# A change to a kernel

A Trainium2 kernel in raw Bass. Each change is traced through the code before it is run; then its result is given, and at the end why.

## The inputs

The reference program's inputs, by name, type and shape:

~~~text
x: float32 [8, 128, 256]
ctx_512: float32 [8, 128, 64]
L0_attn_Wq: float32 [256, 256]
L0_attn_bq: float32 [256]
L0_attn_Wk: float32 [256, 256]
L0_attn_bk: float32 [256]
L0_attn_Wv: float32 [256, 256]
L0_attn_bv: float32 [256]
L0_attn_Wo: float32 [256, 256]
L0_attn_bo: float32 [256]
L0_ffn_gate_w: float32 [8, 256]
L0_ffn_W: float32 [256, 256]
L0_ffn_atoms: float32 [64, 2048]
L0_ffn_expert_atom_weights: float32 [8, 64]
L0_ffn_importance: float32 [8, 2048]
L0_ffn_mask_idx: int32 [2048]
L1_attn_Wq: float32 [256, 256]
L1_attn_Wk: float32 [64, 256]
L1_attn_Wv: float32 [64, 256]
L1_attn_Wo: float32 [256, 256]
L1_xattn_Wq: float32 [256, 256]
L1_xattn_Wkv_expand: float32 [512, 64]
L1_xattn_Wout: float32 [256, 256]
L1_ffn_gate_w: float32 [256, 32]
L1_ffn_w_gate: float32 [32, 256, 176]
L1_ffn_w_up: float32 [32, 256, 176]
L1_ffn_w_down: float32 [32, 176, 256]
L1_ffn_sw_gate: float32 [256, 352]
L1_ffn_sw_up: float32 [256, 352]
L1_ffn_sw_down: float32 [352, 256]
~~~

## The kernel

This version passes the check below. Parts that the changes do not touch are left out, as marked.

~~~python
from contextlib import ExitStack
import numpy as np
import concourse.bass as bass
from concourse import mybir
F32 = mybir.dt.float32
F32R = mybir.dt.float32r
BF16 = mybir.dt.bfloat16
I32 = mybir.dt.int32
U32 = mybir.dt.uint32
ALU = mybir.AluOpType
ACT = mybir.ActivationFunctionType
AX = mybir.AxisListType
B, S, D = 8, 128, 256
KT = D // 128
CTX = 64
EPS = 1e-5
MASKED = -1e30
E0, ATOMS, NS = 8, 64, 2048
E1, TOP, MI = 32, 6, 176
GROUPS, TOP_GROUPS = 4, 2
UNITS = E1 + 2
MH = MI // 2
EQ = 4
LOW = 18
ENTRIES = B * TOP
PART = 6
SHARE = 2
SROWS = 128 // SHARE
SUBS = (ENTRIES * S + E1 * (SROWS - 1)) // SROWS
SLOTS = -(-SUBS // SHARE) + 3 & ~3
GROUPS_OF_SUBS = SLOTS * SHARE // 128 + (SLOTS * SHARE % 128 > 0)
COL = 32
class Cfg:
    def __init__(self, name, wide, causal, scale, own_kv, project, rope, bias, out):
        self.name, self.causal, self.scale = name, causal, scale
        self.wide = wide
        self.own_kv, self.project, self.rope, self.bias, self.out = own_kv, project, rope, bias, out
        self.pairs = 2 if wide else 4
        self.d = 16 if wide else 8
        self.heads = 16 if wide else 32
        self.maxima = 4 if wide else 8
    def values(self, vaug):
        if self.wide:
            return vaug[:, 0:16 * COL].rearrange("p (h r) -> p h r", r=COL)[:, :, 0:self.d + 1]
        halves = vaug[:, 0:2 * (4 * COL + COL // 2)].rearrange("p (s z) -> p s z", s=2)
        return halves[:, :, 0:4 * COL].rearrange("p s (m r) -> p s m r", r=COL)[:, :, :, 0:self.d + 1]
    def kv_heads(self, v):
        if self.wide:
            return v.rearrange("p (h e) -> p h e", e=self.d)
        return v.rearrange("p (s m e) -> p s m e", s=2, e=self.d)
    def stationary(self, vaug, kv):
        at = kv * COL if self.wide else kv // 4 * (4 * COL + COL // 2) + kv % 4 * COL - kv // 4 * (COL // 2)
        return vaug[:, at:at + COL]
ATTN0 = Cfg("a0", True, True, 0.25, True, True, False, True, True)
CROSS0 = Cfg("x0", False, False, 8.0 ** -0.5, False, False, False, False, False)
ATTN1 = Cfg("a1", False, True, 8.0 ** -0.5, True, True, True, False, True)
CROSS1 = Cfg("x1", True, True, 0.25, False, True, False, False, True)
def wait_apart(T, eng, sem, value):
    eng.wait_ge(sem, value)
    eng.sem_inc(T.passed, 1)
class Stage:
    def __init__(self, nc, prefix):
        self.nc, self.prefix, self.sems = nc, prefix, []
    def sem(self, name):
        self.sems.append(self.nc.alloc_semaphore(f"{self.prefix}_{name}"))
        return self.sems[-1]
    def __enter__(self):
        return self
    def __exit__(self, *failed):
        if not failed[0]:
            self.nc.clear_and_free_semaphores(self.sems)
            self.nc.all_engine_barrier()
def attention(nc, cfgs, T, F):
    first_cfg = cfgs[0]
    V = B * len(cfgs)
    own = [cfgs[v // B] for v in range(V)]
    n = [cfg.pairs for cfg in own]
    before = [sum(n[:v]) for v in range(V + 1)]
    def has(v):
        return 0 <= v < V
    def hosted(w):
        return max([n[v] for v in (w, w + 1) if has(v)] or [n[0] if w < 0 else n[-1]])
    def nth(v, kind):
        return sum(kind(own[u]) for u in range(v + 1))
    projected = lambda cfg: cfg.project
    projected_v = lambda cfg: cfg in (ATTN0, CROSS1)
# ... lines 87 to 90 left out
    with Stage(nc, first_cfg.name) as stage, ExitStack() as ctx:
        sem = stage.sem
        xt_done = sem("xt_done")
        xt_copied = sem("xt_copied")
        proj_done = sem("proj_done")
        vproj_done = sem("vproj_done")
        staged = sem("staged")
        pads_cleared = sem("pads_cleared")
        t2_done = sem("t2_done")
        q_ready = sem("q_ready")
        k_ready = sem("k_ready")
        v_ready = sem("v_ready")
        v_cleared = sem("v_cleared")
        v_ones = sem("v_ones")
        s_done = sem("s_done")
        max_done = sem("max_done")
        nm_hi = sem("nm_hi")
        nm_split = sem("nm_split")
        nmt_done = sem("nmt_done")
        nm_copied = sem("nm_copied")
        st_done = sem("st_done")
        exp_done = sem("exp_done")
        pv_done = sem("pv_done")
        pvs_copied = sem("pvs_copied")
        pvt_done = sem("pvt_done")
        rec_done = sem("rec_done")
        att_ready = sem("att_ready")
        at_done = sem("at_done")
        at_copied = sem("at_copied")
        out_done = sem("out_done")
        bias_done = sem("bias_done")
        res_done = sem("res_done")
        stat_done = sem("stat_done")
        aggr_done = sem("aggr_done")
        var_done = sem("var_done")
        rstd_done = sem("rstd_done")
        ln_done = sem("ln_done")
        placed = sem("placed")
        rope_a = sem("rope_a")
        block = ctx.enter_context(nc.Block())
        PA, PB, M, PV = T.PA, T.PB, T.M, T.PV
        SB, STB = T.SB, T.STB
        def s_pair(w, c):
            nxt, soon = w + 1, w + 2
            if c == hosted(w) - 1 and has(soon):
                return soon, 0
            if has(nxt) and c + 1 < n[nxt]:
                return nxt, c + 1
            return None
        def t_pair(w, c):
            return (w, c) if has(w) and c < n[w] else None
        def previous(w, c):
            if c == 0:
                return t_pair(w - 1, hosted(w - 1) - 1)
            return t_pair(w, c - 1)
        def vaug(v):
            return (T.vaug_wide if own[v].wide else T.vaug)[v % 3]
        if first_cfg is ATTN0:
            @block.sync
            def _(sp):
                sp.wait_ge(T.low_cleared, 1)
                T.low_count = load_units(T.arrays, T, range(LOW), sp, T.low_loaded)
        @block.tensor
        def _(pe):
            def transpose_x(m):
                if not (has(m) and own[m].project):
                    return
                if m > 0:
                    pe.wait_ge(q_ready, m)
                    pe.wait_ge(v_ready, m)
                if m >= B:
                    pe.wait_ge(ln_done, m - B + 1)
                pe.sem_inc(T.passed, 1)
                for j in range(KT):
                    last = pe.transpose(PA[:, j * 128:(j + 1) * 128], T.x_all[:, m % B, j * 128:(j + 1) * 128], T.ident[:])
                if not own[m].own_kv:
                    last = pe.transpose(PA[0:CTX, 256:384], T.c_all[:, m % B, :], T.ident[:])
                last.then_inc(xt_done, 1)
            def project(m):
                if not (has(m) and own[m].project):
                    return
                cfg = own[m]
# ... lines 173 to 175 left out
                x = [T.xT[:, j * 128:(j + 1) * 128] for j in range(KT)]
                if cfg is ATTN1:
                    for out, w in ((PA[:, 0:320], T.a1_wqkv[:, :, 0:320]), (PB[:, 0:64], T.a1_wqkv[:, :, 320:384])):
                        for j in range(KT):
                            last = pe.matmul(out, x[j], w[:, j, :], start=(j == 0), stop=(j == KT - 1))
                    last.then_inc(proj_done, 1)
                    return
                wq = T.a0_wqk if cfg is ATTN0 else T.x1_wq
                for a in range(2):
                    for j in range(KT):
                        pe.matmul(PA[:, a * 128:(a + 1) * 128], wq[:, j, a * 128:(a + 1) * 128], x[j], start=(j == 0), stop=(j == KT - 1))
                for a in range(2):
                    if cfg is ATTN0:
                        for j in range(KT):
                            last = pe.matmul(PB[:, a * 128:(a + 1) * 128], T.a0_wqk[:, j, 256 + a * 128:256 + (a + 1) * 128], x[j],
                                             start=(j == 0), stop=(j == KT - 1))
                    else:
                        last = pe.matmul(PB[:, a * 128:(a + 1) * 128], T.x1_wkv[0:CTX, a * 128:(a + 1) * 128], T.xT[0:CTX, 256:384],
                                         start=True, stop=True)
                last.then_inc(proj_done, 1)
            def project_v(m):
                if not (has(m) and projected_v(own[m])):
                    return
                pe.wait_ge(q_ready, m + 1)
                if own[m] is ATTN0:
                    for j in range(KT):
                        last = pe.matmul(PA[:, 0:256], T.xT[:, j * 128:(j + 1) * 128], T.a0_wv[:, j, :], start=(j == 0), stop=(j == KT - 1))
                else:
                    last = pe.matmul(PA[:, 0:256], T.xT[0:CTX, 256:384], T.x1_wkv[0:CTX, 256:512], start=True, stop=True)
                last.then_inc(vproj_done, 1)
            def transpose_qk(m):
                if not (has(m) and narrow(own[m])):
                    return
                pe.wait_ge(staged, nth(m, narrow))
                if own[m].project:
                    pe.wait_ge(v_ready, m + 1)
                else:
                    if m > 0:
                        pe.wait_ge(q_ready, m)
                        pe.wait_ge(v_ready, m)
                    if m >= 2:
                        pe.wait_ge(nm_copied, m - 1)
                pe.sem_inc(T.passed, 1)
                for g in range(4):
                    pe.transpose(PA[:, g * 128:(g + 1) * 128], T.qs[m % 2][:, g, :], T.ident[:])
                pe.transpose(PB[:, 0:128], T.qs[m % 2][:, 4, :], T.ident[:]).then_inc(t2_done, 1)
            def scores(v, c, u, r):
                j = 2 * (c % 2) + u
                rows = slice(32 * j, 32 * j + 32)
                first = r == 0 and not own[v].causal
                bank = SB[u][:, r * 256:(r + 1) * 256]
                if own[v].wide:
                    q, k = T.qT[v % 3][rows, r * 128:(r + 1) * 128], T.kk[v % 3][rows, r * 256:(r + 1) * 256]
                else:
                    g = 2 * (c // 2) + r
                    q, k = T.qT[v % 3][rows, g * 128:(g + 1) * 128], T.kk[v % 3][rows, 0:256]
                return pe.matmul(bank, q, k, start=first, stop=r == 1, skip_group_check=True)
            def scores_t(v, c, u, r, e):
                j = 2 * (c % 2) + u
                rows = slice(32 * j, 32 * j + 32)
                if own[v].wide:
                    at = 2 * r + e
                    pe.matmul(STB[u][:, at * 128:(at + 1) * 128], T.kk[v % 3][rows, at * 128:(at + 1) * 128],
                              T.qT[v % 3][rows, r * 128:(r + 1) * 128], start=(at == 0 and not own[v].causal), stop=False, skip_group_check=True)
                elif r == 0 and e == 0:
                    kind = c // 2
                    pe.matmul(STB[u][:, :], T.kk[v % 3][rows, kind * 128:(kind + 1) * 128], T.qT[v % 3][rows, :],
                              start=not own[v].causal, stop=False, skip_group_check=True)
            def subtract_max(v, c, u, slot):
                j = 2 * (c % 2) + u
                rows = slice(32 * j, 32 * j + 32)
                which = slot if own[v].wide else 4 + 2 * slot + c // 2
                return pe.matmul(STB[u][:, slot * 128:(slot + 1) * 128], T.sel[rows, which, :], T.nm1[rows, :],
                                 start=False, stop=slot == 3, skip_group_check=True)
            def fill(w, c):
                s, t = s_pair(w, c), t_pair(w, c)
                if s:
                    v, i = s
                    p = before[v] + i
                    if i == 0:
                        pe.wait_ge(q_ready, v + 1)
                        pe.wait_ge(k_ready, v + 1)
                    for u in range(2):
                        if p > 0:
                            pe.wait_ge(max_done, 2 * (p - 1) + u + 1)
                        if own[v].causal:
                            pe.matmul(SB[u][:, :], T.ident_bf[:], T.mask_qk[:], start=True, stop=False, skip_group_check=True)
                if t:
                    v, i = t
                    p = before[v] + i
                    if i == 0:
                        pe.wait_ge(nm_copied, v + 1)
                    for u in range(2):
                        if p > 0:
                            pe.wait_ge(exp_done, 2 * (p - 1) + u + 1)
                        if own[v].causal:
                            pe.matmul(STB[u][:, :], T.ident_bf[:], T.mask_kq[:], start=True, stop=False, skip_group_check=True)
                for r in range(2):
                    if s:
                        for u in range(2):
                            last = scores(*s, u, r)
                            if r == 1:
                                last.then_inc(s_done, 1)
                    if t:
                        for e in range(2):
                            for u in range(2):
                                scores_t(*t, u, r, e)
                if t:
                    for slot in range(4):
                        for u in range(2):
                            last = subtract_max(*t, u, slot)
                            if slot == 3:
                                last.then_inc(st_done, 1)
            def transpose_maxima(m):
                if not has(m):
                    return
                pe.wait_ge(nm_split, m + 1)
                pe.wait_ge(k_ready, min(m + 2, V))
                pe.transpose(PB[:, 0:128], T.nm[:, :].bitcast(F32), T.ident[:]).then_inc(nmt_done, 1)
            def values(pair):
                if not pair:
                    return
                v, c = pair
                cfg, t = own[v], before[v] + c
                pe.wait_ge(exp_done, 2 * t + 2)
                if c == 0:
                    pe.wait_ge(v_ready, v + 1)
                    if v > 0:
                        pe.wait_ge(att_ready, v)
                for r in range(2):
                    for x in range(4):
                        if cfg.wide:
                            u, kv, slot, first = x // 2, 8 * r + 4 * c + x, 2 * r + x % 2, c == 0 and r == 0
                            quarter, at = kv % 4, kv // 4
                        else:
                            u, kv, slot, first = r, 4 * (c % 2) + 2 * r + c // 2, x, c == 0 and r == 0
                            quarter, at = x, kv % 4
                        last = pe.matmul(PV[quarter * COL:(quarter + 1) * COL, at * 128:(at + 1) * 128], cfg.stationary(vaug(v), kv),
                                         T.pt[2 * (t % 2) + u][:, slot * 128:(slot + 1) * 128], start=first, stop=c == n[v] - 1, skip_group_check=True)
                last.then_inc(pv_done, 1)
            def transpose_pv(m):
                if not has(m):
                    return
                wait_apart(T, pe, pvs_copied, m + 1)
                for j in range(4):
                    last = pe.transpose(PV[:, j * 128:(j + 1) * 128], T.pvs[:, j * 128:(j + 1) * 128], T.ident[:])
                last.then_inc(pvt_done, 1)
            def transpose_att(m):
                if not (has(m) and own[m].out):
                    return
                pe.wait_ge(att_ready, m + 1)
                if m > 0:
                    pe.wait_ge(res_done, m)
                for j in range(KT):
                    last = pe.transpose(M[:, j * 128:(j + 1) * 128], T.att[:, j * 128:(j + 1) * 128], T.ident[:])
                last.then_inc(at_done, 1)
            def project_out(m):
                if not (has(m) and own[m].out):
                    return
                pe.wait_ge(at_copied, nth(m, with_out))
                for j in range(KT):
                    last = pe.matmul(M[:, 0:256], T.atT[:, j * 128:(j + 1) * 128], T.wo[own[m].name][:, j, :],
                                     start=(j == 0), stop=(j == KT - 1))
                last.then_inc(out_done, 1)
            for w, c, count in hosts:
                fill(w, c)
                if count == 2 and c == 0:
                    project(w + 2)
                    transpose_qk(w + 2)
# ... lines 345 to 361 left out
                elif c == 2:
                    values(previous(w, c))
                    transpose_att(w - 1)
                    project_out(w - 1)
                else:
                    values(previous(w, c))
                    transpose_maxima(w + 1)
                    transpose_x(w + 3)
        @block.scalar
        def _(act):
            def copy_xt(m):
                if not (has(m) and own[m].project):
                    return
                act.wait_ge(xt_done, nth(m, projected))
                last = act.activation(T.xT[:, 0:256], PA[:, 0:256], ACT.Copy)
                if not own[m].own_kv:
                    last = act.activation(T.xT[0:CTX, 256:384], PA[0:CTX, 256:384], ACT.Copy)
                last.then_inc(xt_copied, 1)
            def copy_q(m, wide):
                if not has(m) or own[m] is ATTN0 or own[m].wide != wide:
                    return
                if wide:
                    act.wait_ge(proj_done, nth(m, projected))
                else:
                    act.wait_ge(t2_done, nth(m, narrow))
                width = 256 if wide else 512
                act.activation(T.qT[m % 3][:, 0:width], PA[:, 0:width], ACT.Copy).then_inc(q_ready, 1)
            def copy_v(m, cfgs):
                if not has(m) or own[m] not in cfgs:
                    return
                if m % B < 3:
                    act.wait_ge(v_ones, 6)
                if own[m] is CROSS1:
                    act.wait_ge(vproj_done, nth(m, projected_v))
                    v = PA[:, 0:256]
                elif own[m] is ATTN1:
                    act.wait_ge(proj_done, nth(m, projected))
                    v = PB[:, 0:64]
                else:
                    if m % B >= 3:
                        act.wait_ge(pv_done, before[m - 2])
                    v = T.c_all[:, m % B, :]
                act.activation(own[m].values(vaug(m))[..., 0:own[m].d], own[m].kv_heads(v), ACT.Copy).then_inc(v_ready, 1)
            def exponentials(pair):
                if not pair:
                    return
                v, c = pair
                t = before[v] + c
                if t >= 2:
                    act.wait_ge(pv_done, t - 1)
                for u in range(2):
                    act.wait_ge(st_done, 2 * t + u + 1)
                    act.activation(T.pt[2 * (t % 2) + u][:, :], STB[u][:, :], ACT.Exp, scale=own[v].scale).then_inc(exp_done, 1)
            def copy_pv(m):
                if not has(m):
                    return
                act.wait_ge(pv_done, before[m + 1])
                act.activation(T.pvs[:, :], PV[:, :], ACT.Copy).then_inc(pvs_copied, 1)
            def copy_maxima(m):
                if not has(m):
                    return
                act.wait_ge(nmt_done, m + 1)
                act.activation(T.nm1[:, :], PB[:, 0:128], ACT.Copy).then_inc(nm_copied, 1)
            def copy_att(m):
                if not (has(m) and own[m].out):
                    return
                act.wait_ge(at_done, nth(m, with_out))
                act.activation(T.atT[:], M[:, 0:256], ACT.Copy).then_inc(at_copied, 1)
            for w, c, count in hosts:
                exponentials(t_pair(w, c))
                if count == 2 and c == 0:
                    copy_q(w + 2, True)
                    copy_q(w + 2, False)
                    copy_pv(w - 1)
                    copy_v(w + 2, (ATTN1, CROSS0, CROSS1))
                elif count == 2:
                    copy_maxima(w + 1)
                    copy_xt(w + 3)
                    copy_att(w - 1)
                elif c == 0:
                    copy_pv(w - 1)
                    copy_v(w + 2, (ATTN1, CROSS0))
                    copy_q(w + 2, True)
                elif c == 1:
                    copy_q(w + 2, False)
                    copy_v(w + 2, (CROSS1,))
                elif c == 2:
                    copy_att(w - 1)
                else:
                    copy_maxima(w + 1)
                    copy_xt(w + 3)
        @block.vector
        def _(dve):
            def rope(m):
                if not has(m) or own[m] is not ATTN1:
                    return
                d = own[m].d
# ... lines 459 to 475 left out
            def queries(m):
                if not has(m) or own[m] is not ATTN0:
                    return
                dve.wait_ge(proj_done, m + 1)
                dve.tensor_tensor(T.qT[m % 3][:, 0:256].rearrange("p (a q) -> p a q", a=2), PA[:, 0:256].rearrange("p (a q) -> p a q", a=2),
                                  T.b_q[:].unsqueeze(2).broadcast_to([128, 2, 128]), ALU.add).then_inc(q_ready, 1)
            def keys(m, wide):
                if not has(m) or own[m].wide != wide:
                    return
                if not wide:
                    dve.wait_ge(t2_done, nth(m, narrow))
                    dve.tensor_tensor(T.kk[m % 3][:, 0:256].rearrange("p (e k) -> p e k", e=2), PB[:, 0:128].unsqueeze(1).broadcast_to([128, 2, 128]),
                                      T.kinds[:, 2:4].unsqueeze(2).broadcast_to([128, 2, 128]), ALU.mult).then_inc(k_ready, 1)
                    return
                dve.wait_ge(proj_done, nth(m, projected))
                out = T.kk[m % 3][:, :].rearrange("p (a e k) -> p a e k", a=2, e=2)
                k = PB[:, 0:256].rearrange("p (a k) -> p a k", a=2)
                if own[m] is ATTN0:
                    for e in range(2):
                        last = dve.scalar_tensor_tensor(out[:, :, e, :], k, T.kinds[:, e:e + 1], T.b_k[:, e, :].unsqueeze(2).broadcast_to([128, 2, 128]),
                                                        ALU.mult, ALU.add)
                    last.then_inc(k_ready, 1)
                else:
                    shape = [128, 2, 2, 128]
                    dve.tensor_tensor(out, k.unsqueeze(2).broadcast_to(shape), T.kinds[:, 0:2].unsqueeze(1).unsqueeze(3).broadcast_to(shape),
                                      ALU.mult).then_inc(k_ready, 1)
            def value_rows(m):
                if not has(m) or own[m] is not ATTN0:
                    return
                if m < 3:
                    dve.wait_ge(v_ones, 6)
                dve.wait_ge(vproj_done, m + 1)
                dve.tensor_tensor(own[m].values(vaug(m))[..., 0:own[m].d], own[m].kv_heads(PA[:, 0:256]), own[m].kv_heads(T.b_v[:]), ALU.add).then_inc(v_ready, 1)
            def maxima(pair):
                if not pair:
                    return
                v, c = pair
                for u in range(2):
                    dve.wait_ge(s_done, 2 * (before[v] + c) + u + 1)
                    at = 4 * (c // 2)
                    dve.tensor_reduce(T.nmf[v % 2][:, 2 * (c % 2) + u, at:at + 4], SB[u][:, :].rearrange("p (h k) -> p h k", h=4),
                                      AX.X, ALU.max, negate=True).then_inc(max_done, 1)
            def split_maxima(m):
                if not has(m):
                    return
                heads = own[m].maxima
                nm = T.nm[:, :].rearrange("p (j r) -> p j r", j=4)
                dve.wait_ge(max_done, 2 * before[m + 1])
                if m > 0:
                    dve.wait_ge(nmt_done, m)
                dve.tensor_copy(nm[:, :, 0:heads], T.nmf[m % 2][:, :, 0:heads]).then_inc(nm_hi, 1)
                dve.wait_ge(nm_hi, m + 1)
                dve.tensor_tensor(nm[:, :, heads:2 * heads], T.nmf[m % 2][:, :, 0:heads], nm[:, :, 0:heads].bitcast(F32), ALU.subtract).then_inc(nm_split, 1)
            def normalise(m):
# ... lines 530 to 533 left out
                if own[m].wide:
# ... lines 535 to 537 left out
                    shape = [128, 16, d]
                else:
                    pv = PV[:, :].rearrange("p (h s e) -> p h s e", s=2, e=COL // 2)
                    att = T.att[:, :].rearrange("p (s h e) -> p h s e", s=2, e=d)
# ... lines 542 to 545 left out
                if m > 0:
                    if own[m - 1].out:
                        dve.wait_ge(at_done, nth(m - 1, with_out))
                    else:
                        dve.wait_ge(res_done, m)
                dve.tensor_tensor(att, pv[..., 0:d], rec.unsqueeze(len(shape) - 1).broadcast_to(shape), ALU.mult).then_inc(att_ready, 1)
            def residual(m):
# ... lines 553 to 557 left out
                if own[m].out:
# ... lines 559 to 562 left out
                    dve.wait_ge(out_done, nth(m, with_out))
                    dve.tensor_tensor(T.res[:], M[:, 0:256], x, ALU.add).then_inc(res_done, 1)
                else:
                    dve.wait_ge(att_ready, m + 1)
                    dve.tensor_tensor(T.res[:], T.att[:], x, ALU.add).then_inc(res_done, 1)
                dve.wait_ge(res_done, m + 1)
                dve.bn_stats(T.stats[:], T.res[:]).then_inc(stat_done, 1)
                wait_apart(T, dve, stat_done, m + 1)
# ... lines 571 to 573 left out
            def norm(m):
                if not has(m):
                    return
                dve.wait_ge(rstd_done, m + 1)
                dve.tensor_scalar(T.x_all[:, m % B, :], T.res[:], T.mv[:, 0:1], T.rstd[:], ALU.subtract, ALU.mult).then_inc(ln_done, 1)
            for w, c, count in hosts:
# ... lines 580 to 582 left out
                if c == 0:
                    norm(w - 2)
                    rope(w + 2)
                    queries(w + 2)
                    keys(w + 2, True)
                if count == 2 and c == 0:
                    keys(w + 2, False)
                    value_rows(w + 2)
                    normalise(w - 1)
                if count == 4 and c == 1:
                    normalise(w - 1)
                    keys(w + 2, False)
                    value_rows(w + 2)
                if c == count - 1:
                    residual(w - 1)
            if first_cfg is ATTN0:
                dve.wait_ge(T.later_loaded, T.later_count)
                dve.tensor_copy(T.before_bf[:], T.before[:])
# ... lines 601 to 603 left out
            def stage_qk(m):
                if not has(m) or own[m] is not CROSS0:
                    return
                pool.wait_ge(ln_done, m - B + 1)
                if m - B >= 2:
                    pool.wait_ge(t2_done, m - B - 1)
                out = T.qs[m % 2][:, 0:4, :].rearrange("p g (j z) -> p g j z", z=32)
                x = T.x_all[:, m % B, :].rearrange("p (j e g d) -> p g j e d", j=4, e=2, g=4)
                for e in range(2):
                    pool.tensor_copy(out[:, :, :, 8 * e:8 * e + 8], x[:, :, :, e, :])
                pool.tensor_copy(T.qs[m % 2][:, 4, :].rearrange("p (j z) -> p j z", z=32)[:, :, 0:16],
                                 T.c_all[:, m % B, :].rearrange("p (j z) -> p j z", z=16)).then_inc(staged, 1)
            def rstd(m):
                if not has(m):
                    return
                pool.wait_ge(var_done, m + 1)
                if m > 0:
                    pool.wait_ge(ln_done, m)
                pool.tensor_tensor(T.rstd[:], T.vare[:], T.half[:], ALU.pow).then_inc(rstd_done, 1)
            def place_entries(t):
                if not (has(t) and first_cfg is ATTN0):
                    return
                if t > 0:
                    wait_apart(T, pool, placed, t * 16)
                pool.indirect_dma_start(F.table[:, :], bass.IndirectOffsetOnAxis(ap=F.pos[:, t:t + 1], axis=0),
                                        F.sum8[:, t, :], None).then_inc(placed, 16)
# ... lines 630 to 649 left out
    def __init__(self, nc, start, end):
        self.nc, self.at, self.end = nc, start, end
    def __call__(self, name, shape, dt=F32):
        size = int(np.prod(shape[1:])) * (2 if dt == BF16 else 4)
        size = (size + 31) // 32 * 32
        assert self.at + size <= self.end, f"{name} does not fit: {self.at + size} > {self.end}"
        t = self.nc.alloc_sbuf_tensor_at(name, list(shape), dt, offset=self.at)
        self.at += size
        return t
class Tensors:
    pass
def flat(x_all, t):
    return x_all[:, bass.ds(t, 1), :].rearrange("p a c -> p (a c)")
def ktiles(w):
    return w.rearrange("(k p) n -> p k n", p=128)
def broadcast(v):
    return v.rearrange("(a n) -> a n", a=1).broadcast_to([128, v.shape[0]])
def load_first(nc, a, T, F, banks):
# ... lines 668 to 684 left out
    ST = NS // 128
    with Stage(nc, "m") as stage, ExitStack() as ctx:
# ... lines 687 to 715 left out
        def _(eng):
            eng.wait_ge(v, 1)
            eng.activation(F.eaw[:], F.eaw[:], ACT.Exp, bias=F.eawmax[:], accum_out=F.eawsum[:]).then_inc(act, 1)
            eng.activation(F.imp[:], F.imp[:], ACT.Exp, scale=-1.0).then_inc(act, 1)
        @block.tensor
        def _(pe):
# ... lines 722 to 736 left out
        def _(dve):
# ... lines 738 to 743 left out
            def equal_places(t):
                if t == 0:
                    dve.wait_ge(columns_ready, 1)
                if t >= EQ:
                    dve.wait_ge(eq_used, t - EQ + 1)
                dve.tensor_scalar(F.eq[t % EQ][:], F.idx_row[:], F.col_f[:, t:t + 1], None, ALU.is_equal).then_inc(eq_ready, 1)
            dve.tensor_reduce(F.eawmax[:], F.eaw[:], AX.X, ALU.max, negate=True).then_inc(v, 1)
            dve.wait_ge(act, 1)
            dve.reciprocal(F.eawsum[:], F.eawsum[:]).then_inc(v, 1)
# ... lines 753 to 795 left out
        def _(pool):
            pool.memset(T.wd[64:128, UNITS - LOW:, :, :].rearrange("p u j n -> p (u j n)"), 0.0).then_inc(T.low_cleared, 1)
def ffn0(nc, T, F, banks):
    STEPS = 11
    with Stage(nc, "f0") as stage, ExitStack() as ctx:
# ... lines 801 to 818 left out
        def _(sp):
            for j in range(KT):
                sp.dma_start(F.m_re[:, j, :], F.table[j * 128 * 256:(j + 1) * 128 * 256, :]
                             .rearrange("(p r) e -> p (r e)", p=128)).then_inc(back, 16)
        @block.tensor
        def _(pe):
            def transpose_x(t):
                if t > 0:
                    pe.wait_ge(xt_copied, t)
                for j in range(KT):
                    last = pe.transpose(tr[:, j * 128:(j + 1) * 128], T.x_all[:, t, j * 128:(j + 1) * 128], T.ident[:])
                last.then_inc(xt_done, 1)
# ... lines 831 to 851 left out
        def _(act):
            act.wait_ge(back, 16 * KT)
            act.activation(F.m[:, 0, :, :], F.m_re[:, 0, :].rearrange("p (r e) -> p e r", e=E0), ACT.Copy).then_inc(m_ready, 1)
            for t in range(B):
                act.wait_ge(xt_done, t + 1)
                if t >= 2:
                    act.wait_ge(pair_done, 4 * t - 4)
                act.activation(F.xT[t % 2][:], tr[:, 0:256], ACT.Copy).then_inc(xt_copied, 1)
                act.wait_ge(step, t * STEPS + 3)
                act.activation(F.wexp[:], F.wdiff[:], ACT.Exp).then_inc(weight_exp, 1)
        @block.gpsimd
        def _(pool):
            for t in range(B):
                pool.wait_ge(var_done, t + 1)
                pool.tensor_tensor(T.rstd[:], T.vare[:], T.half[:], ALU.pow).then_inc(rstd_done, 1)
# ... lines 867 to 871 left out
                def after(k):
                    dve.wait_ge(step, t * STEPS + k)
# ... lines 874 to 920 left out
def route(nc, a, T, G, banks):
    with Stage(nc, "r") as stage, ExitStack() as ctx:
# ... lines 923 to 926 left out
        exp_done = sem("exp_done")
# ... lines 928 to 948 left out
            def add_share(t):
                if t == 0:
                    pool.wait_ge(x_stored, 16)
                pool.wait_ge(share_ready, t + 1)
                pool.tensor_tensor(T.x_all[:, t, :], T.x_all[:, t, :], G.share[t % 2][:], ALU.add).then_inc(shared, 1)
# ... lines 954 to 962 left out
        def _(sp):
            sp.dma_start(G.x_rows.rearrange("(t p) c -> p t c", p=128), T.x_all[:]).then_inc(x_stored, 16)
            sp.wait_ge(T.high_cleared, 1)
            T.high_count = load_units(a, T, range(LOW, UNITS), sp, T.high_loaded)
            sp.wait_ge(x_stored, 16)
        @block.tensor
        def _(pe):
# ... lines 970 to 981 left out
            def gate_up(v):
                if v >= 2:
                    pe.wait_ge(sil_ready, v - 1)
                for j in range(KT):
                    last = pe.matmul(gu[v % 2][:, 0:2 * MI], G.xT[:, v // 2, j * 128:(j + 1) * 128], T.wgu[:, v % 2, j, :],
                                     start=(j == 0), stop=(j == KT - 1))
                last.then_inc(gu_done, 1)
            def transpose_h(v):
                pe.wait_ge(h_ready, v + 1)
                if v >= 2:
                    pe.wait_ge(ht_ready, v - 1)
                for j in range(2):
                    last = pe.transpose(tr[v % 2][0:MH, j * 128:(j + 1) * 128], G.h[v % 2][:, j * MH:(j + 1) * MH], T.ident[:])
                last.then_inc(tr_done, 1)
            def down(v):
                pe.wait_ge(ht_ready, v + 1)
                t = v // 2
                if v % 2 == 0 and t >= 2:
                    pe.wait_ge(share_ready, t - 1)
                for j in range(2):
                    last = pe.matmul(share[t % 2][:, 0:D], G.hT[v % 2][:, j * 128:(j + 1) * 128], T.wd[:, UNITS - 1 - v % 2, j, :],
                                     start=(v % 2 == 0 and j == 0), stop=(v % 2 == 1 and j == 1))
                if v % 2 == 1:
                    last.then_inc(down_done, 1)
            def rank():
                pe.wait_ge(chosen_ready, 1)
                pe.matmul(table[:, 0:B * E1], T.before_bf[:], G.chosen_bf[:], start=True, stop=True)
                pe.matmul(table[:, B * E1:2 * B * E1], T.ones_bf[:], G.chosen_bf[:], start=True, stop=True).then_inc(ranked, 1)
            def collect(part):
                pe.wait_ge(onehot_ready, part + 1)
                for c in range(PART):
                    last = pe.matmul(logits[:, 0:2 * SLOTS], G.row_hot[:, part % 2, c, :],
                                     G.slot_hot[:, part % 2, c, :, :].rearrange("p a s -> p (a s)"),
                                     start=(part == 0 and c == 0), stop=(part == ENTRIES // PART - 1 and c == PART - 1))
                last.then_inc(placed, 1)
# ... lines 1017 to 1036 left out
        def _(act):
# ... lines 1038 to 1040 left out
            act.wait_ge(logits_done, 1)
            act.activation(G.score[:], logits[:, 0:B * E1], ACT.Exp, scale=-1.0).then_inc(exp_done, 1)
            def silu(v):
                act.wait_ge(gu_done, v + 1)
                if v >= 2:
                    act.wait_ge(h_ready, v - 1)
                act.activation(G.sil[v % 2][:], gu[v % 2][:, 0:MI], ACT.Silu)
                act.activation(G.up[v % 2][:], gu[v % 2][:, MI:2 * MI], ACT.Copy).then_inc(sil_ready, 1)
# ... lines 1049 to 1064 left out
        def _(dve):
            done = 0
            def then(ins):
                nonlocal done
                done += 1
                ins.then_inc(step, 1)
                dve.wait_ge(step, done)
            for par in range(2):
                dve.memset(G.hT[par][64:128, :], 0.0).then_inc(padded, 1)
            dve.wait_ge(exp_done, 1)
            then(dve.tensor_scalar(G.score[:], G.score[:], 1.0, None, ALU.add))
            then(dve.reciprocal(G.score[:], G.score[:]))
# ... lines 1077 to 1161 left out
def load_units(a, T, units, eng, sem):
    lo, hi = max(units.start - 2, 0), units.stop - 2
    at, end = lo + 2, hi + 2
# ... lines 1165 to 1171 left out
    for j in range(KT):
        rows = slice(j * 128, (j + 1) * 128)
        eng.dma_start(T.wgu[:, at:end, j, 0:MI], a["L1_ffn_w_gate"][lo:hi, rows, :].rearrange("e p m -> p e m")).then_inc(sem, 16)
        eng.dma_start(T.wgu[:, at:end, j, MI:2 * MI], a["L1_ffn_w_up"][lo:hi, rows, :].rearrange("e p m -> p e m")).then_inc(sem, 16)
    for e in range(lo, hi):
        eng.dma_start(T.wd[0:MH, UNITS - 3 - e, :, :], a["L1_ffn_w_down"][e].rearrange("(j p) n -> p j n", p=MH)).then_inc(sem, 16)
    return 16 * count
def experts(nc, a, T, G, banks):
    with Stage(nc, "e") as stage, ExitStack() as ctx:
# ... lines 1181 to 1196 left out
        def in_order(step):
            for c in range(-5, SLOTS + 1):
                step(c)
        def has(n):
            return 0 <= n < SLOTS
        def landed(n, back=0):
            return (n // 4 + 1 - back) * 16
        @block.gpsimd
        def _(pool):
            def step(c):
                n = c + 5
                if has(n):
                    if n >= 4:
                        pool.wait_ge(xt_done, n - 3)
                    pool.indirect_dma_start(G.xg[n % 4][:], None, G.x_rows[:, :],
                                            bass.IndirectOffsetOnAxis(ap=G.x_row[:, n:n + 1], axis=0)).then_inc(gathered[n % 4], 16)
                n = c
                if has(n):
                    pool.wait_ge(out_ready, n + 1)
                    pool.indirect_dma_start(G.out_rows[:, :], bass.IndirectOffsetOnAxis(ap=G.out_row[:, n:n + 1], axis=0),
                                            G.og[n % 4][:], None).then_inc(scattered[n % 4], 16)
# ... lines 1218 to 1223 left out
            def load_unit(n):
                if has(n):
                    unit[n] = pe.value_load(G.unit[0:1, SHARE * n:SHARE * n + 1], min_val=0, max_val=UNITS - 1)
# ... lines 1227 to 1275 left out
        def _(act):
            def step(c):
# ... lines 1278 to 1287 left out
                if has(n):
                    if n >= 2:
                        act.wait_ge(gu_done, n - 1)
                    act.activation(G.wgu[n % 2][:], T.wgu[:, bass.ds(unit, 1), :, :].rearrange("p a k n -> p (a k) n"), ACT.Copy).then_inc(wgu_ready, 1)
                n = c + 1
                if has(n):
# ... lines 1294 to 1299 left out
        def _(dve):
            def step(c):
# ... lines 1302 to 1312 left out
                if has(n):
                    if n >= 2:
                        dve.wait_ge(down_done, n - 1)
                    unit = dve.value_load(G.unit[0:1, SHARE * n + 1:SHARE * n + 2], min_val=0, max_val=UNITS - 1)
                    dve.tensor_copy(G.wd[n % 2][:], T.wd[:, bass.ds(unit * -1 + (UNITS - 1), 1), :, :].rearrange("p a k n -> p (a k) n")).then_inc(wd_ready, 1)
            dve.wait_ge(T.low_loaded, T.low_count)
            dve.wait_ge(T.high_loaded, T.high_count)
# ... lines 1320 to 1332 left out
        def _(act):
            for t in range(1, B, 2):
                act.dma_start(G.y[:, t, :, :], entries[t]).then_inc(loaded[t], 16)
        @block.gpsimd
        def _(pool):
            pool.wait_ge(res, sums + B + 1)
            pool.tensor_tensor(G.rstd[:], G.vare[:], T.half[:, 0:1].broadcast_to([128, B]), ALU.pow).then_inc(rstd_done, 1)
        @block.sync
        def _(sp):
            for t in range(0, B, 2):
                sp.dma_start(G.y[:, t, :, :], entries[t]).then_inc(loaded[t], 16)
            for t in range(B):
                sp.wait_ge(res, sums + B + 1 + t + 1)
                sp.dma_start(out[t, :, :], T.x_all[:, t, :]).then_inc(stored, 16)
            sp.wait_ge(stored, 16 * B)
# ... lines 1348 to 1372 left out
def store(nc, T, out):
    with ExitStack() as c2:
        st = c2.enter_context(nc.semaphore("st"))
        block = c2.enter_context(nc.Block())
        @block.sync
        def _(sp):
            sp.wait_ge(T.low_loaded, T.low_count)
            sp.dma_start(out.rearrange("b p c -> p b c"), T.x_all[:]).then_inc(st, 16)
            sp.wait_ge(st, 16)
STAGES = ("x0", "f0", "x1", "f1")
def decoder(nc, a, out):
    with ExitStack() as ctx:
        T, F, G = Tensors(), Tensors(), Tensors()
        banks = [ctx.enter_context(nc.psum_tensor(f"bank{i}", [128, 512], F32)) for i in range(8)]
        T.SB, T.STB, T.PV, T.PA, T.PB, T.M = banks[0:2], banks[2:4], banks[4], banks[5], banks[6], banks[7]
# ... lines 1388 to 1392 left out
        T.wgu = units("wgu", [128, UNITS, KT, 2 * MI])
        middle = units.at
        T.wd = units("wd", [128, UNITS, 2, D])
        T.x_all = keep("x_all", [128, B, D])
        T.ident = keep("ident", [128, 128])
        T.half = keep("half", [128, 1])
        T.iota = keep("iota", [128, E1])
        T.lower = keep("lower", [128, GROUPS * GROUPS])
        T.row, T.columns_bf = keep("row", [128, 2]), keep("columns_bf", [128, 128], BF16)
        T.spare = keep("spare", [128, SLOTS])
        T.before_bf, T.ones_bf = keep("before_bf", [128, 128], BF16), keep("ones_bf", [128, 128], BF16)
        T.f1_gate = keep("f1_gate", [128, KT, E1])
        T.rstd, T.vare = keep("rstd", [128, 1]), keep("vare", [128, 1])
        T.stats, T.mv = keep("stats", [128, 6]), keep("mv", [128, 2])
# ... lines 1407 to 1415 left out
        keep.at = onehots_end = max(keep.at, onehots.at)
# ... lines 1417 to 1421 left out
        G.before, G.tied = keep("g_before", [128, B, GROUPS, GROUPS]), keep("g_tied", [128, B, GROUPS, GROUPS])
# ... lines 1423 to 1431 left out
        G.unit = keep("g_unit", [1, SLOTS * SHARE], I32)
# ... lines 1433 to 1437 left out
        slot = Memory(nc, first, behind + B * TOP * E1 * 2)
# ... lines 1439 to 1444 left out
        G.x_rows = nc.dram_tensor("x_rows", [B * S, D], F32).ap()
        G.out_rows = nc.dram_tensor("out_rows", [(ENTRIES + SLOTS) * 128, D], F32).ap()
# ... lines 1447 to 1449 left out
        at = Memory(nc, shared_start, shared_end)
        T.before, T.columns = early("before", [128, 128]), early("columns", [128, 128])
        T.masks, T.kinds, T.rope = early("masks", [128, 256]), early("kinds", [128, 4]), early("rope", [128, 16])
        T.rounds, T.sel = early("rounds", [128, 12]), early("sel", [128, 12, 128], F32R)
        T.c_all = early("c_all", [128, B, CTX])
        T.ident_bf = early("ident_bf", [128, 128], BF16)
        T.mask_qk, T.mask_kq = early("mask_qk", [128, 512], BF16), early("mask_kq", [128, 512], BF16)
        T.b_q, T.b_kk, T.b_k, T.b_v, T.b_o = early("b_q", [128, 2]), early("b_kk", [128, 2]), early("b_k", [128, 2, 2]), early("b_v", [128, 256]), early("b_o", [128, 256])
        T.a0_wqk, T.a0_wv, T.a0_wo = early("a0_wqk", [128, KT, 512]), early("a0_wv", [128, KT, 256]), early("a0_wo", [128, KT, 256])
        T.a1_wqkv, T.a1_wo = early("a1_wqkv", [128, KT, 384]), early("a1_wo", [128, KT, 256])
        T.x1_wq, T.x1_wkv, T.x1_wo = early("x1_wq", [128, KT, 256]), early("x1_wkv", [CTX, 512]), early("x1_wo", [128, KT, 256])
        T.wo = {"a0": T.a0_wo, "a1": T.a1_wo, "x1": T.x1_wo}
        T.f0_wg = early("f0_wg", [128, KT, 264])
        T.nm, T.nmf = at("nm", [128, 128], F32R), [at(f"nmf{i}", [128, 4, 8]) for i in range(2)]
        ff = Memory(nc, at.at, shared_end)
        T.qT, T.kk = ([at(f"{n}{i}", [128, 512]) for i in range(3)] for n in ("qT", "kk"))
        T.nm1 = at("nm1", [128, 128], F32R)
        T.qs = [at(f"qs{i}", [128, 5, 128]) for i in range(2)]
        T.pt = [at(f"pt{i}", [128, 512]) for i in range(4)]
        T.vaug_wide = [at(f"vaug_wide{i}", [128, 16 * COL]) for i in range(3)]
        T.vaug = [at(f"vaug{i}", [128, 2 * (4 * COL + COL // 2)]) for i in range(3)]
        T.pvs = at("pvs", [128, 512])
        T.xT = at("xT", [128, 384])
        T.att, T.atT, T.rec, T.res, T.xb = at("att", [128, D]), at("atT", [128, D]), at("rec", [128, 32]), at("res", [128, D]), at("xb", [128, D])
        T.rope_a, T.rope_b = at("rope_a", [128, 320]), at("rope_b", [128, 320])
        T.arrays = a
        ST = NS // 128
        F.table = nc.dram_tensor("sparse_table", [D * D, E0], F32).ap()
        F.m, F.m_re = ff("f_m", [128, KT, E0, D]), ff("f_m_re", [128, KT, D * E0])
        own = Memory(nc, ff.at, shared_end)
# ... lines 1480 to 1490 left out
        T.passed, T.later_loaded, T.low_loaded, T.low_cleared, T.high_loaded, T.high_cleared = (
            ctx.enter_context(nc.semaphore(n)) for n in ("passed", "later_loaded", "low_loaded", "low_cleared", "high_loaded", "high_cleared"))
# ... lines 1493 to 1524 left out
TRANSPOSED = ("L0_attn_Wq", "L0_attn_Wk", "L0_attn_Wv", "L0_attn_Wo", "L1_attn_Wk", "L1_attn_Wv", "L1_attn_Wo",
              "L1_xattn_Wq", "L1_xattn_Wkv_expand", "L1_xattn_Wout", "L0_ffn_W", "L0_ffn_gate_w")
def layout(inputs):
    a = {k: np.asarray(v) for k, v in inputs.items()}
    for name in TRANSPOSED:
        a[name] = a[name].T
    a["L1_attn_Wq"] = a["L1_attn_Wq"].reshape(8, 4, 8, D).transpose(1, 0, 2, 3).reshape(D, D).T
    for name in ("L0_attn_bq", "L0_attn_bk"):
        a[name] = a[name].reshape(2, 128).T
    a["importance"] = a.pop("L0_ffn_importance").reshape(E0, NS // 128, 128).transpose(2, 1, 0).reshape(128, -1)
    a["mask_idx_columns"] = a["L0_ffn_mask_idx"].reshape(NS // 128, 128).T
    a = {k: np.ascontiguousarray(v) for k, v in a.items()}
    a.update(constants())
    return a
def kernel(**inputs):
    import concourse.bacc as bacc
    from concourse.bass_utils import run_bass_kernel_spmd
    nc = bacc.Bacc("TRN2", target_bir_lowering=False, num_devices=1)
    arrays = {f"in_{k}": v for k, v in layout(inputs).items()}
    aps = {k[3:]: nc.dram_tensor(k, v.shape, mybir.dt.from_np(v.dtype), kind="ExternalInput").ap() for k, v in arrays.items()}
    out = nc.dram_tensor("out", (B, S, D), F32, kind="ExternalOutput").ap()
    decoder(nc, aps, out)
    return run_bass_kernel_spmd(nc, [arrays], core_ids=[0]).results[0]["out"]
~~~

## The check

Each version is built for the chip and then run in the instruction-level simulator with its race detector on. The run must end, and the outputs must be finite and agree with the reference within bounds. A version can fail by a data race, a semaphore race, a deadlock, NaN or inf, wrong values, a read of memory that it has not written, or a refusal by the build. The simulator fills memory that was never written with NaN and refuses most reads of bytes that still belong to an earlier tile.

## Change 1, to the kernel above

~~~diff
--- before.py
+++ after.py
@@ -129,7 +129,14 @@
         rope_a = sem("rope_a")
         block = ctx.enter_context(nc.Block())
         PA, PB, M, PV = T.PA, T.PB, T.M, T.PV
-        SB, STB = T.SB, T.STB
+        SB = T.SB
+        def st_bank(v, c, u):
+            if own[v] is not CROSS0:
+                return T.STB[u]
+            return [*T.STB, M][(2 * (before[v] + c) + u) % 3] if v > B else T.STB[u]
+        def emptied(v, c, u):
+            unit = 2 * (before[v] + c) + u
+            return unit - 2 if own[v] is CROSS0 and v > B + 1 else unit - 1
         def s_pair(w, c):
             nxt, soon = w + 1, w + 2
             if c == hosted(w) - 1 and has(soon):
@@ -235,17 +242,17 @@
                 rows = slice(32 * j, 32 * j + 32)
                 if own[v].wide:
                     at = 2 * r + e
-                    pe.matmul(STB[u][:, at * 128:(at + 1) * 128], T.kk[v % 3][rows, at * 128:(at + 1) * 128],
+                    pe.matmul(st_bank(v, c, u)[:, at * 128:(at + 1) * 128], T.kk[v % 3][rows, at * 128:(at + 1) * 128],
                               T.qT[v % 3][rows, r * 128:(r + 1) * 128], start=(at == 0 and not own[v].causal), stop=False, skip_group_check=True)
                 elif r == 0 and e == 0:
                     kind = c // 2
-                    pe.matmul(STB[u][:, :], T.kk[v % 3][rows, kind * 128:(kind + 1) * 128], T.qT[v % 3][rows, :],
+                    pe.matmul(st_bank(v, c, u)[:, :], T.kk[v % 3][rows, kind * 128:(kind + 1) * 128], T.qT[v % 3][rows, :],
                               start=not own[v].causal, stop=False, skip_group_check=True)
             def subtract_max(v, c, u, slot):
                 j = 2 * (c % 2) + u
                 rows = slice(32 * j, 32 * j + 32)
                 which = slot if own[v].wide else 4 + 2 * slot + c // 2
-                return pe.matmul(STB[u][:, slot * 128:(slot + 1) * 128], T.sel[rows, which, :], T.nm1[rows, :],
+                return pe.matmul(st_bank(v, c, u)[:, slot * 128:(slot + 1) * 128], T.sel[rows, which, :], T.nm1[rows, :],
                                  start=False, stop=slot == 3, skip_group_check=True)
             def fill(w, c):
                 s, t = s_pair(w, c), t_pair(w, c)
@@ -265,11 +272,13 @@
                     p = before[v] + i
                     if i == 0:
                         pe.wait_ge(nm_copied, v + 1)
+                    if own[v] is CROSS0 and v == B + 1 and i == 0:
+                        pe.wait_ge(res_done, B)
                     for u in range(2):
                         if p > 0:
-                            pe.wait_ge(exp_done, 2 * (p - 1) + u + 1)
+                            pe.wait_ge(exp_done, emptied(v, i, u))
                         if own[v].causal:
-                            pe.matmul(STB[u][:, :], T.ident_bf[:], T.mask_kq[:], start=True, stop=False, skip_group_check=True)
+                            pe.matmul(st_bank(v, i, u)[:, :], T.ident_bf[:], T.mask_kq[:], start=True, stop=False, skip_group_check=True)
                 for r in range(2):
                     if s:
                         for u in range(2):
@@ -411,7 +420,7 @@
                     act.wait_ge(pv_done, t - 1)
                 for u in range(2):
                     act.wait_ge(st_done, 2 * t + u + 1)
-                    act.activation(T.pt[2 * (t % 2) + u][:, :], STB[u][:, :], ACT.Exp, scale=own[v].scale).then_inc(exp_done, 1)
+                    act.activation(T.pt[2 * (t % 2) + u][:, :], st_bank(v, c, u)[:, :], ACT.Exp, scale=own[v].scale).then_inc(exp_done, 1)
             def copy_pv(m):
                 if not has(m):
                     return
~~~

### Trace

1. The diff, in order.
 - Hunk 1: `STB` is no longer a local name. `st_bank(v, c, u)` chooses a PSUM bank: for CROSS0 with `v > B`, a rota of three, `[*T.STB, M]`, indexed by unit number; otherwise `T.STB[u]`. `emptied` gives the `exp_done` count to wait for: unit-1, or unit-2 for CROSS0 with `v > B + 1`.
 - Hunk 2: `scores_t` and `subtract_max` write `st_bank(v, c, u)`.
 - Hunk 3: `fill` gains a `res_done >= B` wait at v = 9, i = 0, and the `exp_done` wait takes `emptied`. The mask matmul follows the bank.
 - Hunk 4: the Exp on ScalarE reads `st_bank(v, c, u)`.

2. Numbers. The calls to `attention` are left out; `stage_qk` uses `m - B` for CROSS0 and ATTN0 starts a stage, so the traced stage is ATTN0 for v = 0..7 (2 pairs each) and CROSS0 for v = 8..15 (4 pairs each). Then `before[8]` = 16, `before[9]` = 20, `before[10]` = 24, `before[15]` = 44. A unit is 2*(before[v]+c)+u. For ATTN0, ATTN1 and CROSS1 both helpers return the old bank and the old value, since 2*(p-1)+u+1 = 2p+u-1 = unit-1.

3. First entry into the rota. The last pair of v = 8 is p = 19, units 38 and 39, on STB[0] and STB[1]. For v = 9, c = 0, unit 40 has 40 % 3 = 1, STB[1], and unit 41 has 41 % 3 = 2, M. Is unit 40 allowed to overwrite STB[1] while Exp of unit 39 reads it? For u = 0 the wait is 39, which covers units 0..38 only, so this would be short by one. But CROSS0 is not causal, so no matmul stands between the two waits: the u loop next runs `pe.wait_ge(exp_done, emptied(v, i, u))` with u = 1, value 40, before any `scores_t`. Forty Exps cover unit 39. The second wait closes it.

4. The rest of v = 9: c = 1, p = 21, units 42 (STB[0]) and 43 (STB[1]). The larger wait is 42, so units 0..41 are read out. The same holds for c = 2 and c = 3: every earlier unit is done.

5. The relaxed waits. v = 10, c = 0: p = 24, units 48 (STB[0]) and 49 (STB[1]). The waits are 46 and 47; the larger covers units 0..46. The previous holders are 45 (45 % 3 = 0) and 46 (46 % 3 = 1), both covered. Unit 47 may still be read, and 47 % 3 = 2 is M, untouched by this pair. Middle, v = 12, c = 1: p = 33, units 66 (0) and 67 (1), wait 65, covers 0..64; holders 63 and 64; pending 65 sits in bank 2. Last, v = 15, c = 3: p = 47, units 94 (1) and 95 (2), wait 93, covers 0..92; holders 91 and 92; pending 93 sits in bank 0. In general a pair's two units and the one pending unit are three consecutive numbers, hence three banks, so no bank is written by TensorE while ScalarE reads it. The Trainium skill's PSUM page makes that bank separation the collision rule.

6. Is a count of `exp_done` enough to say which unit finished? Only ScalarE increments it, one per Exp in order u = 0, u = 1, and the PSUM page has ScalarE's queue strict FIFO. `st_done` is likewise raised per unit in the order u = 0, 1 at slot 3. The Exp waits for `2 * t + u + 1` and then reads the bank of the same (v, c, u), so reader and writer agree on the bank. `v` and `c` come from `v, c = pair`, and both blocks see the helper from the enclosing function.

7. The new tenant of M. Older users: `transpose_att` and `project_out` on TensorE, `copy_att` on ScalarE, and the residual add `T.res[:], M[:, 0:256], x` on VectorE. The first two return for CROSS0 because `out` is False, so the last M use belongs to m = 7. Its VectorE read carries `.then_inc(res_done, 1)`, the eighth increment. ScalarE's read precedes it: `at_copied`, then `project_out`, then `out_done`, then the add. So `res_done >= 8` orders all of them before unit 41, the first write to M. Parts of `residual` and `normalise` are left out; no printed line reads M after that add. The CROSS0 branch of `residual` reads `T.att`, not M. `res_done` is raised only by VectorE, so later counts still satisfy the wait.

8. Can that wait hang? TensorE waits at w = 9, c = 0. VectorE's eighth `res_done` comes from `residual(7)` at host w = 8, c = 3. It needs `out_done` 8, issued by `project_out(7)` at w = 8, c = 2, earlier on TensorE. That needs `copy_att(7)` at ScalarE's w = 8, c = 2, behind Exp of (8, 2), whose `st_done` comes from `fill(8, 2)`. VectorE's maxima up to that host need `fill(8, 3)` at most, whose `s_pair` is (10, 0). None of these sits behind w = 9 on TensorE. The relaxed `exp_done` values only ask for less. No cycle is visible.

9. Accumulation bits. `scores_t` for CROSS0 runs once per unit, `STB`-wide: output 128 partitions by 512 columns, `start` True. That clears and writes all of M, so residue from projections cannot leak. `subtract_max` then accumulates over four 128-column slots, ending at 512. The unit's matmuls share rows 32j..32j+31, so one row tile serves the bank; u = 0 and u = 1 use different banks. The next unit in the bank comes from a different row tile, but only after Exp of the old unit, which followed its last matmul.

10. Does anything else lean on the stronger wait? `T.pt` is reused behind `pv_done >= t - 1`; `values` still waits `exp_done >= 2 * t + 2`. `T.nm1` for the next v is written after `exponentials` of the host's last pair, which waited for both `st_done` counts. `T.kk` is rewritten behind `t2_done`, from a transpose issued after `scores_t` of the old holder on TensorE, whose matmuls complete in program order. `T.qT` is rewritten behind `t2_done` too. SB keeps `max_done`. None needs the dropped count.

11. Legality and the stage's end. M is a [128, 512] fp32 bank like STB; TensorE writes it and ScalarE reads it. No space is added. `Stage.__exit__` ends in `all_engine_barrier()`, so the following stage meets M after the last Exp. The `STB` name was removed; the printed uses are all converted, leaving left-out lines as the only residue of doubt.

12. Weighing. No fault was found. The riskiest new access is unit 41's write to M at v = 9, closed by `pe.wait_ge(res_done, B)`; next is the relaxed wait from v = 10, closed by the second `emptied` count of 2p-1. The forecast is that this version passes.

Verdict before the run: it passes the check (chance of passing: 90 in 100).

### Result

The version passed the check. It also gave the right result on a Trainium2 chip.

## Why change 1 passed

A near version failed with a data race:

~~~text
PsumBankConflict: PSUM bank conflict (core 0): DVE READ(bank7) and the earlier PE WRITE(bank7) both use PSUM bank 7, partitions 0-31, and nothing orders them: the earlier instruction is PE instruction #1074 and engine DVE is only synchronized with PE instructions through #1053.
Prior Instruction I-1775 :  PE Matmult out=[dt.float32@bank7_set:[[512, 128], [1, 512]]] in=[dt.float32@qT0_156_set+16384:[[512, 32], [1, 512]], dt.float32@kk0_159_set+16384:[[512, 32], [1, 128]]] start_tensor_calc=True stop_tensor_calc=False tile_size=(32, 128) tile_position=(32, 0) 
[cut]
~~~

From that version to this one:

~~~diff
--- before.py
+++ after.py
@@ -273,4 +273,6 @@
                     if i == 0:
                         pe.wait_ge(nm_copied, v + 1)
+                    if own[v] is CROSS0 and v == B + 1 and i == 0:
+                        pe.wait_ge(res_done, B)
                     for u in range(2):
                         if p > 0:
~~~

The rota hands bank 7 (`T.M`, `banks[7]`) to CROSS0 scores from v = 9. That bank's last other use is VectorE's `dve.tensor_tensor(T.res[:], M[:, 0:256], x, ALU.add)` for m = 7, ATTN0's last view, at host w = 8, c = 3. By the `exp_done` waits alone TensorE may reach unit 41 (41 % 3 = 2, M) before that add. The line `pe.wait_ge(res_done, B)` at v = 9, i = 0 closes this: the eighth `res_done` rides on that add.

The near version lacks only that wait. Its message names "DVE READ(bank7)" against an earlier "PE WRITE(bank7)" that nothing orders. The Matmult has `tile_position=(32, 0)`, reads `qT0` and `kk0`, and writes 512 columns: that fits v = 9 (9 % 3 = 0), c = 0, u = 1, which is unit 41. The DVE reader is not named; it is likely the residual add of m = 7.

The deciding rule comes from the message, and the PSUM page agrees: two engines on one bank and quadrant must be ordered.

From v = 10 the relaxed count is safe too: a pair waits for 2p-1 Exps, and its two units and the one pending are three consecutive numbers, so three banks.

The trace in hindsight. The forecast was right, for the right cause. Step 7 decided it: the last M use is m = 7's add, and `res_done >= 8` orders it before unit 41; the near version's message shows the race that returns without that wait. Steps 3 to 5 recount correctly: wait 40 covers units 0..39, wait 47 covers 0..46, wait 93 covers 0..92. One clause of step 9 is too general: units 38 (v = 8, c = 3, u = 0) and 42 (v = 9, c = 1, u = 0) follow each other in STB[0] with the same j = 2, so the next unit is not always from a different row tile; nothing rests on it, since the Exp of the old unit is waited for either way. 

Step 2 inferred the pairing of ATTN0 with CROSS0, step 7 rested on unprinted parts of `residual` and `normalise`, and steps 8 and 11 on unprinted host order and remaining `STB` uses. The pass leaves no hang, race or stray name there in the simulator; the chip run gave the right result.

To carry over. When a PSUM bank with an earlier user on another engine is added to a rota, find that bank's last old reader and check that the first new write is ordered after that reader, which the rota's own waits may not do.
